# A change to a kernel

A Trainium2 kernel in raw Bass. Each change is traced through the code before it is run; then its result is given, and at the end why.

## The inputs

From the reference program:

~~~python
kernel_name = 'mk_xattn_ffn_d1_seqx_r8_e438d3'
~~~

The reference program's inputs, by name, type and shape:

~~~text
x: float32 [64, 64, 128]
ctx_1024: float32 [64, 64, 128]
mask_BxS2_ff1: float32 [64, 64]
L0_xattn_Wq: float32 [128, 128]
L0_xattn_bq: float32 [128]
L0_xattn_Wk: float32 [128, 128]
L0_xattn_bk: float32 [128]
L0_xattn_Wv: float32 [128, 128]
L0_xattn_bv: float32 [128]
L0_xattn_Wo: float32 [128, 128]
L0_xattn_bo: float32 [128]
L0_ffn_gate_w: float32 [128, 8]
L0_ffn_c_fc: float32 [8, 128, 512]
L0_ffn_fc_bias: float32 [8, 1, 512]
L0_ffn_c_proj: float32 [8, 512, 128]
L0_ffn_proj_bias: float32 [8, 1, 128]
~~~

## The kernel

This version passes the check below. Parts that the changes do not touch are left out, as marked.

~~~python
from contextlib import ExitStack
import concourse.bass as bass
import numpy as np
from concourse import mybir
F32 = mybir.dt.float32
F32R = mybir.dt.float32r
BF16 = mybir.dt.bfloat16
I32 = mybir.dt.int32
U32 = mybir.dt.uint32
ALU = mybir.AluOpType
ACT = mybir.ActivationFunctionType
AX = mybir.AxisListType
P = 128
# ... lines 14 to 16 left out
def wait_before(engine, sem, value, met):
    if not isinstance(value, int):
        value = engine.compute_val(value)
    engine.wait_ge(met, 1)
    engine.wait_ge(sem, value)
def wait_later(engine, sem, value):
    if not isinstance(value, int) or value > 0:
        engine.wait_ge(sem, value)
class Chain:
    def __init__(self, engine, sem, per, turn):
        self.engine, self.sem, self.per, self.base, self.k = engine, sem, per, turn * per, 0
    def step(self, instruction):
        self.k += 1
        instruction.then_inc(self.sem, 1)
        self.engine.wait_ge(self.sem, self.base + self.k)
    def mark(self, instruction):
        self.k += 1
        instruction.then_inc(self.sem, 1)
    def end(self):
        assert self.k == self.per, (self.k, self.per)
def xattn_moe(nc, x, ctx_in, mask, wq, bq, wk, bk, wv, bv, wo, bo, gate_w, c_fc, fc_bias, c_proj, proj_bias, out):
    B, S, D = x.shape
    E, _, HID = c_fc.shape
    N = B * S
    H, DH = 16, D // 16
# ... lines 42 to 46 left out
    CAP = int(1.25 * N * 2 / E)
    J = CAP // P
    HC = HID // P
    LINE = 2 * N
    ROW = D + 3
    SCALE = float(np.float32(1.0) / np.sqrt(np.float32(DH)))
    LOOPS = (GROUPS - 2) // 2
    assert S == 64 and D == P and CAP == J * P and GROUPS % 2 == 0 and E == 8
# ... lines 55 to 57 left out
    lines = nc.dram_tensor("lines", [E * LINE, ROW], F32, kind="Internal").ap()
    lines_fill = lines.rearrange("(e l) r -> e l r", e=E)[:, N:N + CAP, :].rearrange("e (p j) r -> p e (j r)", p=P)
    out_rows = out.rearrange("b s d -> (b s) d")
    with ExitStack() as stack:
        def sb(name, shape, dt=F32):
            return stack.enter_context(nc.sbuf_tensor(name, shape, dt))
        def sem(name):
            return stack.enter_context(nc.semaphore(name))
        bank = [stack.enter_context(nc.psum_tensor(f"bank{i}", [P, 512], F32)) for i in range(8)]
        score_bank, pt_bank, r_bank, o_bank, misc_a, misc_b = bank[0:2], bank[2], bank[3], bank[4:6], bank[6], bank[7]
# ... lines 68 to 70 left out
        before = sb("before", [P, P], BF16)
# ... lines 72 to 75 left out
        slot = sb("slot", [P, J])
# ... lines 77 to 82 left out
        w_in = sb("w_in", [P, 4, D])
        wq_s, wk_s, wv_s, wo_s = (w_in[:, i, :] for i in range(4))
        gate_s = sb("gate_s", [P, E])
        cols = sb("cols", [P, 3])
        q_scale = sb("q_scale", [P, 2])
        q_bias = sb("q_bias", [P, 2])
        bo_b = sb("bo_b", [P, D])
        out_bias = sb("out_bias", [P, D])
# ... lines 91 to 95 left out
        pj_b = sb("pj_b", [P, E, D])
        res = sb("res", [P, TILES, D])
# ... lines 98 to 100 left out
        ctx_s = [sb(f"ctx_s{i}", [P, TG, D]) for i in range(2)]
        xn = [sb(f"xn{i}", [P, TG, D]) for i in range(2)]
# ... lines 103 to 130 left out
        place = sb("place", [P, TG, 2, E])
        place_f = sb("place_f", [P, TG, 2])
        start_i = sb("start_i", [P, E], I32)
        n_first = sb("n_first", [P, E])
        n_all = sb("n_all", [P, E])
        first_f = sb("first_f", [P, E])
        xs = [sb(f"xs{i}", [P, J, ROW]) for i in range(2)]
        fc_s = [sb(f"fc_s{i}", [P, HID]) for i in range(2)]
        pj_s = [sb(f"pj_s{i}", [P, HC, D]) for i in range(2)]
        xsT = [[sb(f"xsT{i}_{part}", [P, CAP], F32R) for part in ("high", "low")] for i in range(2)]
        fc_r = [[sb(f"fc_r{i}_{part}", [P, HID], F32R) for part in ("high", "low")] for i in range(2)]
        hT = sb("hT", [P, HC, CAP])
        y_s = [k_blk[0][:, 0:3, :].rearrange("p a b -> p (a b)")[:, 0:CAP].rearrange("p (j d) -> p j d", d=D),
               k_blk[0][:, 4:7, :].rearrange("p a b -> p (a b)")[:, 0:CAP].rearrange("p (j d) -> p j d", d=D)]
        y_at = [sb(f"y_at{i}", [P, J], I32) for i in range(2)]
# ... lines 146 to 152 stand in the diff
            scores_done top_done shifted exp_done sum_step recip_done probsT_done probsT_copied
            heads_done recipT_copied o_scaled o_joined res_done ln2_step rstd2_done row_done
            route_step chosen_done gap_exp place_step scattered0 scattered1
            window_step start_done xs_loaded0 xs_loaded1 fc_loaded0 fc_loaded1 pj_loaded0 pj_loaded1
            xsT_done xsT_step xsT_split fc_step fc_split up_done gelu_done down_done slot_step y_done y_step y_scattered0 y_scattered1
            stored""".split()
        s = {n: sem(n) for n in names}
        x_loaded0, ln1_step = s["x_loaded0"], s["ln1_step"]
# ... lines 161 to 166 stand in the diff
        MIDDLE = dict(logits=0, choose=1, exp_gap=2, cT=0, xT=1, k=1, q=2, join1=2, attn=3, v=4, ranks=2, place=3, residual=5,
                      join0=6, normalise2=6, x2T=7)
        LAST = dict(logits=0, choose=1, exp_gap=2, ranks=1, place=2, join1=1, attn=2, residual=4, normalise2=5, x2T=5,
                    join0=6, logits1=6, choose1=7, ranks1=7)
        def groups(engine, body):
            body(0, 0, 0, True, False)
            body(1, 0, 1, False, False)
            with engine.Fori(1, GROUPS // 2 - 1) as i:
                body(2 * i, i, 0, False, False)
                body(2 * i + 1, i, 1, False, False)
            body(GROUPS - 2, GROUPS // 2 - 1, 0, False, False)
            body(GROUPS - 1, GROUPS // 2 - 1, 1, False, True)
        def experts(engine, body):
            body(0, 0, 0, False)
            body(1, 0, 1, False)
# ... lines 182 to 188 left out
        def _(sp):
            def load_ctx(g, par):
                sp.dma_start(ctx_s[par][:, :, :], ctx_v[:, bass.ds(g * TG, TG), :]).then_inc(ctx_loaded[par], 16)
            def store_residual(g):
                wait_before(sp, s["res_done"], g + 1, s["consts_made"])
                sp.dma_start(out_v[:, bass.ds(g * TG, TG), :], res[:, bass.ds(g * TG, TG), :]).then_inc(s["stored"], 16)
            def place_keys(g, par):
                wait_before(sp, s["k_copied"], g + 1, s["consts_made"])
                for pair in range(PAIRS):
                    r = slice(2 * DH * pair, 2 * DH * (pair + 1))
                    sp.dma_start(k_blk[par][r, pair, :], kT[r, :]).then_inc(k_placed[par], 16)
            load_ctx(0, 0)
            sp.dma_start(res[:, 0:TG, :], x_v[:, 0:TG, :]).then_inc(x_loaded0, 16)
            sp.dma_start(wk_s, wk).then_inc(s["wk_loaded"], 16)
            for i, w in ((0, wq), (2, wv), (3, wo)):
                sp.dma_start(w_in[:, i, :], w).then_inc(s["w_loaded"], 16)
            sp.dma_start(res[:, TG:TILES, :], x_v[:, TG:TILES, :]).then_inc(s["x_loaded"], 16)
            load_ctx(1, 1)
            sp.wait_ge(s["consts_made"], 1)
            sp.wait_ge(s["keys_cleared0"], 1)
            place_keys(0, 0)
            sp.dma_start(fc_b[:, :], fc_bias).then_inc(s["ffn_loaded"], 16)
            sp.dma_start(pj_b[:, :, :], proj_bias.rearrange("e a d -> a e d").to_broadcast([P, E, D])).then_inc(s["ffn_loaded"], 16)
            sp.wait_ge(s["fill_made"], 2)
            for e in range(E):
                sp.dma_start(lines_fill[:, e, :], fill[:, :, :].rearrange("p j r -> p (j r)")).then_inc(s["filled"], 16)
            def body(g, half, par, first, last):
                if not (last or first):
                    wait_before(sp, s["cT_done"], g, s["consts_made"])
                    load_ctx(g + 1, 1 - par)
                if not last:
                    if not first:
                        wait_before(sp, s["scores_done"], BG * g, s["consts_made"])
# ... lines 222 to 224 left out
            groups(sp, body)
            store_residual(GROUPS - 1)
            def load_weights(e, par):
                sp.dma_start(fc_s[par][:, :], c_fc.rearrange("e d h -> d e h")[:, bass.ds(e, 1), :].rearrange("d e h -> d (e h)")
                             ).then_inc(fc_loaded[par], 16)
                sp.dma_start(pj_s[par][:, :, :], c_proj.rearrange("e (c p) d -> p e c d", p=P)[:, bass.ds(e, 1), :, :]
                             .rearrange("p e c d -> p (e c) d")).then_inc(pj_loaded[par], 16)
            def window_start(e):
                return sp.value_load(start_i[0:1, bass.ds(e, 1)], min_val=0, max_val=E * LINE - CAP)
            def load_window(par, start):
                sp.dma_start(xs[par][:, :, :].rearrange("p j r -> p (j r)"),
                             lines[bass.ds(start, CAP), :].rearrange("(p j) r -> p (j r)", p=P)).then_inc(xs_loaded[par], 16)
            load_weights(0, 0)
            load_weights(1, 1)
            sp.wait_ge(s["start_done"], 1)
# ... lines 240 to 247 stand in the diff
                    wait_before(sp, s["down_done"], J * (e + 1), s["consts_made"])
                    load_weights(e + 2, par)
                    wait_before(sp, s["slot_step"], SLOT_STEPS * (e + 1), s["consts_made"])
                    wait_before(sp, s["xsT_done"], 3 * (e + 1), s["consts_made"])
                    load_window(par, window_start(e + 2))
            sp.wait_ge(s["stored"], 16 * GROUPS)
        @block.gpsimd
        def _(pool):
            pool.memset(ident[:, :], 0.0).then_inc(s["consts_made"], 1)
            pool.memset(before[:, :], 1.0).then_inc(s["consts_made"], 1)
            pool.wait_ge(s["consts_made"], 2)
            pool.affine_select(out=ident[:, :], in_=ident[:, :], compare_op=ALU.not_equal, fill=1.0, base=0,
                               pattern=[[-1, P]], channel_multiplier=1).then_inc(s["consts_made"], 1)
            pool.affine_select(out=before[:, :], in_=before[:, :], compare_op=ALU.is_gt, fill=0.0, base=0,
                               pattern=[[1, P]], channel_multiplier=-1).then_inc(s["consts_made"], 1)
# ... lines 263 to 266 left out
            def rstd(variance, half, out_, n, gate, done):
                pool.tensor_tensor(half, variance, eps_t[:, 0:n], ALU.add).then_inc(s["rstd1_half"], 1)
                pool.wait_ge(s["rstd1_half"], gate)
                pool.tensor_tensor(out_, half, half_t[:, 0:n], ALU.pow).then_inc(done, 1)
            def normalise1(g, par, loop=True):
                wait_later(pool, s["xT_done"], g - 1)
                x_g = res[:, bass.ds(g * TG, TG), :]
                m, q = (a[:, bass.ds(g * TG, TG)].rearrange("p (t b) -> p t b", b=1).to_broadcast([P, TG, D]) for a in (mean1, rstd1))
# ... lines 275 to 277 left out
            def bias_residual(g, read=False):
                if not read:
                    wait_before(pool, s["centred"], g, s["consts_made"])
                r = res[:, bass.ds(g * TG, TG), :]
                pool.tensor_tensor(r, r, out_bias[:, :].rearrange("p (a d) -> p a d", a=1).to_broadcast([P, TG, D]), ALU.add).then_inc(s["biased"], 1)
# ... lines 283 to 291 left out
            pool.iota(slot[:, :], pattern=[[1, J]], base=0, channel_multiplier=J, allow_small_or_imprecise_dtypes=True)
# ... lines 293 to 296 left out
            for i in range(3):
                pool.dma_start(mask_rows[i:i + 1, :, :], mask_p[:, i, :]).then_inc(s["mask_placed"], 16)
# ... lines 299 to 301 left out
            pool.memset(fill[:, :, D + 2:D + 3], NOWHERE).then_inc(s["fill_made"], 1)
# ... lines 303 to 306 left out
            def route(g, half, par, tiles=range(TG)):
                wait_before(pool, s["place_step"], PLACE_STEPS * (g + 1), s["consts_made"])
                for t in tiles:
                    for k in range(2):
                        pool.indirect_dma_start(
                            lines, bass.IndirectOffsetOnAxis(ap=rows_at[par][:, t, k:k + 1], axis=0), row[par][:, t, :], None,
# ... lines 313 to 320 left out
            def spread(n, k):
                wait_later(pool, s["heads_done"], n - 1)
                pool.wait_ge(s["inverted"], n + 1)
                pool.tensor_tensor(recip_rows[k % 2][:, :, :, :].rearrange("p a h c -> p a (h c)"),
                                   recip[:, k % 4, :].rearrange("p (a b) -> p a b", b=1).to_broadcast([P, PAIRS, 2 * DH]),
                                   half_rows[:, :, :].rearrange("p (b h) c -> p b (h c)", b=1).to_broadcast([P, PAIRS, 2 * DH]),
                                   ALU.mult).then_inc(s["recip_done"], 1)
            def body(g, half, par, first, last):
                at = LAST if last else MIDDLE
                for b in range(BG):
                    n = BG * g + b
                    spread(n, b)
                    if b >= TG and not (isinstance(g, int) and g < 2):
                        route(g - 2, half - 1, par, (b - TG,))
                    if not (isinstance(g, int) and g + 2 >= GROUPS):
                        if b == 0:
                            normalise1(g + 2, par)
                        if b == 1:
                            if first:
                                pool.wait_ge(s["out_bias_done"], 2)
# ... lines 341 to 346 left out
                    if isinstance(g, int) and g == 1 and b == BG - 1:
# ... lines 348 to 355 left out
            def scatter(e, half, par, last):
                pool.wait_ge(s["slot_step"], SLOT_STEPS * (e + 1))
                wait_later(pool, y_scattered[1 - par], 16 * J * (half + par))
                for j in range(J):
                    if j % 4 == 0:
                        wait_before(pool, s["y_done"], 3 * e + j // 4 + 1, s["consts_made"])
                    pool.indirect_dma_start(
                        out_rows, bass.IndirectOffsetOnAxis(ap=y_at[par][:, j:j + 1], axis=0), y_s[par][:, j, :], None,
                        bounds_check=N - 1, oob_is_err=False, compute_op=ALU.add).then_inc(y_scattered[par], 16)
            pool.wait_ge(s["stored"], 16 * GROUPS)
            experts(pool, scatter)
            for par in range(2):
                pool.wait_ge(y_scattered[par], 16 * J * E // 2)
        @block.scalar
        def _(act):
# ... lines 371 to 378 stand in the diff
                act.wait_ge(s["cT_done"], g + 1)
                wait_later(act, s["v_done"], g)
                copy(cT[:, :], misc_a[:, :], s["cT_copied"])
            def copy_xT(g):
                act.wait_ge(s["xT_done"], g + 1)
                wait_later(act, s["q_done"], g)
                copy(xT[:, :], misc_b[:, :], s["xT_copied"])
            def copy_k(g, half, par):
                act.wait_ge(s["k_done"], g + 1)
                wait_later(act, k_placed[1 - par], 16 * PAIRS * (half if par == 0 else half + 1))
                copy(kT[:, :], misc_a[:, :], s["k_copied"], bias=cols[:, 1:2])
            def copy_q(g, par):
                act.wait_ge(s["q_done"], g + 1)
                for h2 in range(2):
                    copy(q_blk[par][:, :, h2, :], misc_a[:, :].rearrange("p (b q) -> p b q", b=BG), s["q_copied"],
                         bias=q_bias[:, h2:h2 + 1], scale=q_scale[:, h2:h2 + 1])
            def copy_v(g, par):
                act.wait_ge(s["v_done"], g + 1)
                for pp in range(2):
                    r = slice(S * pp, S * (pp + 1))
                    copy(v_blk[par][r, :, :, pp, :].rearrange("k b j c -> k (b j) c"),
                         misc_a[r, :].rearrange("k (a c) -> k a c", c=2 * DH), s["v_copied"])
# ... lines 401 to 410 left out
                if not first:
                    act.wait_ge(s["o_scaled"], quad)
                copy(rT[:, :], r_bank[:, :], s["recipT_copied"])
            def copy_x2T(g):
                act.wait_ge(s["x2T_done"], g + 1)
                wait_later(act, s["logits_done"], g)
                copy(x2T[:, :], misc_a[:, :], s["x2T_copied"])
            def normalise2(g, half, par):
                act.wait_ge(s["rstd2_done"], g + 1)
                wait_later(act, scattered[par], 16 * 2 * TG * half)
                for t in range(TG):
                    last = act.activation(row[par][:, t, 0:D], res[:, bass.ds(g * TG + t, 1), :].rearrange("p a d -> p (a d)"),
                                          ACT.Identity, bias=rstd2[:, 3, t:t + 1], scale=rstd2[:, 1, t:t + 1])
                last.then_inc(s["row_done"], 1)
            def exp_gap(g):
# ... lines 426 to 433 stand in the diff
            act.wait_ge(s["values_cleared"], 2)
            copy_v(0, 0)
            for n in range(AHEAD):
                exp(n, n)
            def body(g, half, par, first, last):
                for b in range(BG):
                    n = BG * g + b
                    at = LAST if last else MIDDLE
                    if b == 1 and not first:
                        copy_recipT(2 * g - 1, False)
                    if b == 5:
                        copy_recipT(2 * g, first)
                    copy_probsT(n, b, first)
                    if b == at["exp_gap"] and not (isinstance(g, int) and g < 2):
                        exp_gap(g - 2)
                    if not (last and b >= BG - AHEAD):
                        exp(n + AHEAD, b + AHEAD)
                    if not last:
# ... lines 452 to 455 left out
                        if b == at["k"]:
                            copy_k(g + 1, half if par == 0 else half + 1, 1 - par)
# ... lines 458 to 461 left out
                    if not first:
                        if b == at["normalise2"]:
                            normalise2(g - 1, half if par == 1 else half - 1, 1 - par)
# ... lines 465 to 473 left out
            def gelus(e, half, par, last):
                act.wait_ge(s["bias_done"], e + 1)
                for c in range(HC):
                    for i, (a, b) in enumerate(((0, 512), (512, 1024), (1024, CAP))):
# ... lines 478 to 482 left out
        def _(dve):
            v = nc.vector
            v.memset(mask_rows[:, :, :], 0.0).then_inc(s["setup"], 1)
            def ln1(t0, t1, turn):
# ... lines 487 to 489 left out
                ch.step(v.tensor_tensor(m, st[:, :, 1], st[:, :, 4], ALU.add))
# ... lines 491 to 493 left out
                ch.step(v.tensor_tensor(var, st[:, :, 2], st[:, :, 5], ALU.add))
                ch.step(v.tensor_scalar(var, var, 1.0 / D, None, ALU.mult))
                ch.step(v.tensor_tensor(var, var, tmp, ALU.add))
                ch.end()
            dve.wait_ge(x_loaded0, 16)
            for t in range(TG):
                v.bn_stats(stats[:, t, :], res[:, t, :]).then_inc(s["stats_done"], 1)
            dve.wait_ge(s["stats_done"], TG)
            ln1(0, TG, 0)
            dve.wait_ge(s["rstd1_done"], 1)
            for t in range(TG):
                last = v.tensor_scalar(xn[0][:, t, :], res[:, t, :], mean1[:, t:t + 1], rstd1[:, t:t + 1], ALU.subtract, ALU.mult)
            last.then_inc(s["xn_done"], 1)
            dve.wait_ge(s["consts_made"], 5)
            v.reduce_sum(q_scale[:, :], ident[:, :].rearrange("p (a h d) -> p h a d", h=2, d=DH), AX.XY).then_inc(s["out_bias_done"], 1)
# ... lines 509 to 515 stand in the diff
            mch.step(v.tensor_scalar(mask_f[:, 0, :], mask_f[:, 0, :], -1.0e30, None, ALU.mult))
            mch.step(v.tensor_copy(mask_p[:, 0, :], mask_f[:, 0, :]))
            mch.step(v.tensor_tensor(mask_f[:, 1, :], mask_f[:, 0, :], mask_p[:, 0, :], ALU.subtract))
            mch.step(v.tensor_copy(mask_p[:, 1, :], mask_f[:, 1, :]))
            mch.step(v.tensor_tensor(mask_f[:, 0, :], mask_f[:, 1, :], mask_p[:, 1, :], ALU.subtract))
            v.tensor_copy(mask_p[:, 2, :], mask_f[:, 0, :]).then_inc(s["setup"], 1)
            v.memset(three_ones[:, :], 0.0).then_inc(s["ones_made"], 1)
            dve.wait_ge(s["ones_made"], 1)
            v.memset(three_ones[0:3, :], 1.0).then_inc(s["ones_made"], 1)
            v.memset(half_rows[:, :, :], 0.0).then_inc(s["heads_made"], 1)
            dve.wait_ge(s["heads_made"], 1)
            for h2 in range(2):
                v.memset(half_rows[S * h2:S * (h2 + 1), h2, :], 1.0).then_inc(s["heads_made"], 1)
            dve.wait_ge(s["heads_made"], 3)
            dve.wait_ge(s["x_loaded"], 16)
            for t in range(TG, TILES):
# ... lines 532 to 539 stand in the diff
                v.reduce_max(top[:, k % 4, :], sc, AX.X).then_inc(s["top_done"], 1)
            def shift(n, k):
                sc = score_bank[k % 2][:, :].rearrange("p (a k) -> p a k", k=S)
                wait_later(dve, s["probsT_done"], n - 3)
                dve.wait_ge(s["top_done"], n + 1)
                v.tensor_tensor(probs[k % 4][:, :, :], sc,
                                top[:, k % 4, :].rearrange("p (a b) -> p a b", b=1).to_broadcast([P, PAIRS, S]),
                                ALU.subtract).then_inc(s["shifted"], 1)
            def sums(n, k):
                dve.wait_ge(s["exp_done"], n + 1)
                v.reduce_sum(total[:, k % 4, :], probs[k % 4][:, :, :], AX.X).then_inc(s["sum_step"], 1)
            def invert(n, k):
                dve.wait_ge(s["sum_step"], n + 1)
                v.reciprocal(recip[:, k % 4, :], total[:, k % 4, :]).then_inc(s["inverted"], 1)
            def scale_heads(quad, q2):
                dve.wait_ge(s["recipT_copied"], quad + 1)
                v.tensor_tensor(o_mul[q2][:, :, :, :].rearrange("p b h q -> p (b h q)"), o_bank[q2][:, :], rT[:, :], ALU.mult).then_inc(s["o_scaled"], 1)
            def join_heads(quad, par, q2):
                dve.wait_ge(s["o_scaled"], quad + 1)
                v.tensor_tensor(oT[par][:, q2 * 256:(q2 + 1) * 256].rearrange("p (b q) -> p b q", b=4),
                                o_mul[q2][:, :, 0, :], o_mul[q2][:, :, 1, :], ALU.add).then_inc(s["o_joined"], 1)
            def residual(g):
                dve.wait_ge(s["attn_done"], g + 2)
                dve.wait_ge(s["biased"], g + 1)
                r = res[:, bass.ds(g * TG, TG), :]
                v.tensor_tensor(r, misc_b[:, :].rearrange("p (t d) -> p t d", t=TG), r, ALU.add).then_inc(s["res_done"], 1)
            def statistics(g):
                wait_before(dve, s["res_done"], g + 1, s["setup"])
                for t in range(TG):
                    v.bn_stats(stats2[:, t, :], res[:, bass.ds(g * TG + t, 1), :].rearrange("p a d -> p (a d)")).then_inc(s["ln2_step"], 1)
# ... lines 570 to 573 left out
            def read_logits(g):
                dve.wait_ge(s["logits_done"], g + 1)
                v.tensor_copy(logits[:, :, :].rearrange("p t e -> p (t e)"), misc_b[:, 0:TG * E]).then_inc(s["route_step"], 1)
# ... lines 577 to 584 left out
            def choose(g):
                dve.wait_ge(s["route_step"], ROUTE_STEPS * g + 1 + 2 * TG)
                wait_later(dve, s["ranks_done"], g)
                v.tensor_tensor(chosen[:, :, :, :],
                                best_at[:, :, 0:2].rearrange("p t (k a) -> p t k a", a=1).to_broadcast([P, TG, 2, E]),
                                iota8[:, :].rearrange("p (a b e) -> p a b e", a=1, b=1).to_broadcast([P, TG, 2, E]),
                                ALU.is_equal).then_inc(s["route_step"], 1)
                v.tensor_tensor(gap[:, 0, :], best[:, :, 1], best[:, :, 0], ALU.subtract).then_inc(s["chosen_done"], 1)
            def sign_choice(g):
                dve.wait_ge(s["route_step"], ROUTE_STEPS * g + 2 + 2 * TG)
                v.tensor_tensor(signed[:, :, :, :].rearrange("p t k e -> p t (k e)"), chosen[:, :, :, :].rearrange("p t k e -> p t (k e)"),
                                sign[:, :, :].rearrange("p k e -> p (k e)").rearrange("p (a c) -> p a c", a=1).to_broadcast([P, TG, 2 * E]),
                                ALU.mult).then_inc(s["route_step"], 1)
            nr = next_row[:, :, :].rearrange("p k e -> p (k e)")
            def rows_by_expert(g):
                dve.wait_ge(s["ranks_done"], g + 1)
                v.tensor_tensor(place[:, :, :, :].rearrange("p t k e -> p t (k e)"),
                                misc_b[:, 0:TG * 2 * E].rearrange("p (t c) -> p t c", t=TG),
                                nr.rearrange("p (a c) -> p a c", a=1).to_broadcast([P, TG, 2 * E]), ALU.add).then_inc(s["place_step"], 1)
                dve.wait_ge(s["place_step"], PLACE_STEPS * g + 1)
                v.tensor_tensor(nr, misc_b[:, TG * 2 * E:(TG + 1) * 2 * E], nr, ALU.add).then_inc(s["place_step"], 1)
            def rows_of_choice(g):
                v.tensor_tensor(place[:, :, :, :], place[:, :, :, :], chosen[:, :, :, :], ALU.mult).then_inc(s["place_step"], 1)
            def sum_rows(g):
# ... lines 609 to 611 left out
                v.tensor_scalar(gap[:, 2, :], gap[:, 1, :], 1.0, None, ALU.add).then_inc(s["place_step"], 1)
            def first_weight(g, par):
                dve.wait_ge(s["place_step"], PLACE_STEPS * g + 5)
                v.tensor_copy(rows_at[par][:, :, :], place_f[:, :, :])
                v.reciprocal(row[par][:, :, D], gap[:, 2, :]).then_inc(s["place_step"], 1)
            def second_weight(g, par):
                dve.wait_ge(s["place_step"], PLACE_STEPS * g + 6)
                v.tensor_copy(row[par][:, :, D + 2], number[:, bass.ds(g * TG, TG)])
                v.tensor_tensor(row[par][:, :, D + 1], row[par][:, :, D], gap[:, 1, :], ALU.mult).then_inc(s["place_step"], 1)
            def residual_at_once(g):
                residual(g)
                statistics(g)
                mean_variance(g)
            def choose_at_once(g):
                read_logits(g)
                best_logits(g)
                best_experts(g)
                choose(g)
                sign_choice(g)
            def place_at_once(g, par):
                rows_by_expert(g)
                rows_of_choice(g)
                sum_rows(g)
                first_weight(g, par)
                second_weight(g, par)
# ... lines 637 to 642 stand in the diff
                    at = LAST if last else MIDDLE
                    more = not (last and b >= BG - AHEAD)
                    late = not (isinstance(g, int) and g < 2)
                    chain = {} if last else dict(choose=at["choose"] + 1, place=at["place"] + 1, residual=at["residual"])
                    choosing = late and b == chain.get("choose")
                    placing = late and b == chain.get("place")
                    adding = not first and b == chain.get("residual")
                    if more:
                        top_of(n + AHEAD, b + AHEAD)
                    if b == at["join1"] + 1 and not first:
                        join_heads(2 * g - 1, 1 - par, 1)
                    if b == at["join0"] + 1:
                        join_heads(2 * g, par, 0)
                    if adding:
                        residual(g - 1)
# ... lines 658 to 668 left out
                    if more:
                        shift(n + AHEAD, b + AHEAD)
# ... lines 671 to 707 left out
            wch.step(v.tensor_scalar(first_f[:, :], middle[:, :], -float(CAP), None, ALU.add))
            wch.step(v.tensor_scalar(n_all[:, :], next_row[:, 0, :], 1.0, None, ALU.add))
# ... lines 710 to 713 left out
            wch.step(v.tensor_tensor(n_all[:, :], n_all[:, :], n_first[:, :], ALU.add))
            wch.end()
            def split_weights(e, half, par):
                high, low = (part[:, :] for part in fc_r[par])
                dve.wait_ge(fc_loaded[par], 16 * (half + 1))
                v.tensor_copy(high, fc_s[par][:, :]).then_inc(s["fc_step"], 1)
                v.tensor_copy(fc_e[par][:, :], fc_b[:, bass.ds(e * HC, HC)]).then_inc(s["bias_done"], 1)
                dve.wait_ge(s["fc_step"], e + 1)
                v.tensor_tensor(low, fc_s[par][:, :], high, ALU.subtract).then_inc(s["fc_split"], 1)
            def split_tokens(e, par, i):
                a, b = 512 * i, min(512 * (i + 1), CAP)
                high, low = (part[:, a:b] for part in xsT[par])
                dve.wait_ge(s["xsT_done"], 3 * e + i + 1)
                wait_later(dve, s["up_done"], 3 * HC * (e - 1))
                v.tensor_copy(high, bank[4 + i % 2][:, 0:b - a]).then_inc(s["xsT_step"], 1)
                dve.wait_ge(s["xsT_step"], 3 * e + i + 1)
                v.tensor_tensor(low, bank[4 + i % 2][:, 0:b - a], high, ALU.subtract).then_inc(s["xsT_split"], 1)
            def weigh(e, par, i):
                j0, j1 = 4 * i, min(4 * i + 4, J)
                n = j1 - j0
                dve.wait_ge(s["down_done"], J * e + j1)
                v.tensor_tensor(y_s[par][:, j0:j1, :], bank[6 + i % 2][:, 0:n * D].rearrange("p (j d) -> p j d", j=n),
                                pj_b[:, bass.ds(e, 1), :].to_broadcast([P, n, D]), ALU.add).then_inc(s["y_step"], 1)
                dve.wait_ge(s["y_step"], 3 * e + i + 1)
                v.tensor_tensor(y_s[par][:, j0:j1, :], y_s[par][:, j0:j1, :],
# ... lines 739 to 744 stand in the diff
                ch = Chain(dve, s["slot_step"], SLOT_STEPS, e)
                ch.mark(v.tensor_scalar(sel, slot[:, :], n_first[:, bass.ds(e, 1)], None, ALU.is_lt))
                ch.mark(v.tensor_scalar(none, slot[:, :], n_all[:, bass.ds(e, 1)], NOWHERE, ALU.is_ge, ALU.mult))
                ch.step(v.tensor_tensor(diff, w0, w1, ALU.subtract))
                ch.step(v.tensor_tensor(diff, diff, sel, ALU.mult))
                ch.mark(v.tensor_tensor(slot_w[par][:, :], diff, w1, ALU.add))
                ch.mark(v.tensor_tensor(y_at[par][:, :], num, none, ALU.add))
                dve.wait_ge(s["slot_step"], ch.base + SLOT_STEPS)
                ch.end()
            def expert(e, half, par, last):
                weigh_slots(e, half, par)
                if not last:
                    nh = half if par == 0 else half + 1
                    split_weights(e + 1, nh, 1 - par)
                    split_tokens(e + 1, 1 - par, 0)
# ... lines 760 to 771 left out
        def _(pe):
            mm = nc.tensor.matmul
            def transposed(dst, src, done):
                for t in range(TG):
                    last = nc.tensor.transpose(dst[:, t * P:(t + 1) * P], src[:, t, 0:D], ident[:, :])
# ... lines 777 to 780 left out
            def task_xT(g, par):
                pe.wait_ge(s["xn_done"], g + 1)
                transposed(misc_b, xn[par], s["xT_done"])
            def task_k(g):
                pe.wait_ge(s["cT_copied"], g + 1)
                mm(misc_a[:, :], wk_s, cT[:, :], start=True, stop=True).then_inc(s["k_done"], 1)
            def task_q(g):
                pe.wait_ge(s["xT_copied"], g + 1)
                pe.wait_ge(s["k_copied"], g + 1)
                mm(misc_a[:, :], wq_s, xT[:, :], start=True, stop=True).then_inc(s["q_done"], 1)
            def task_v(g):
                pe.wait_ge(s["q_copied"], 2 * (g + 1))
                w = wv_s.rearrange("p (j a c) -> p j a c", a=2, c=2 * DH)
                for b in range(BG):
                    for pp in range(2):
                        last = mm(misc_a[S * pp:S * (pp + 1), b * S:(b + 1) * S].rearrange("k (j c) -> k j c", j=TG),
                                  cT[:, b * S:(b + 1) * S], w[:, :, pp, :], start=True, stop=True)
                last.then_inc(s["v_done"], 1)
            def task_attn(g, par):
                pe.wait_ge(s["o_joined"], 2 * (g + 1))
                for t in range(TG):
                    last = mm(misc_b[:, t * D:(t + 1) * D], oT[par][:, t * P:(t + 1) * P], wo_s, start=True, stop=True)
                last.then_inc(s["attn_done"], 1)
            def task_x2T(g, par):
                pe.wait_ge(s["row_done"], g + 1)
                transposed(misc_a, row[par], s["x2T_done"])
            def task_logits(g):
                pe.wait_ge(s["x2T_copied"], g + 1)
                pe.wait_ge(s["res_done"], g + 1)
                for t in range(TG):
                    for h in range(2):
                        last = mm(misc_b[S * h:S * (h + 1), t * E:(t + 1) * E], x2T[:, t * P + S * h:t * P + S * (h + 1)], gate_s[:, :],
                                  start=True, stop=True)
                last.then_inc(s["logits_done"], 1)
            def task_ranks(g):
                pe.wait_ge(s["route_step"], ROUTE_STEPS * (g + 1))
                c = 2 * E
                sg = signed[:, :, :, :].rearrange("p t k e -> p (t k e)")
                mm(misc_b[:, 0:TG * c], before[:, :], sg, start=True, stop=False, skip_group_check=True)
                for d in range(1, TG):
                    mm(misc_b[:, d * c:TG * c], all_ones[:, :], sg[:, 0:(TG - d) * c], start=False, stop=False, skip_group_check=True)
                for t in range(TG):
                    last = mm(misc_b[:, TG * c:(TG + 1) * c], all_ones[:, :], sg[:, t * c:(t + 1) * c],
                              start=False, stop=t == TG - 1, skip_group_check=True)
                last.then_inc(s["ranks_done"], 1)
            def scores(n, b, par):
                wait_later(pe, s["shifted"], n - 1)
                m = mask_rows[:, bass.ds(n, 1), :].to_broadcast([P, PAIRS, S])
                bank_ = score_bank[b % 2][:, :].rearrange("p (a k) -> p a k", k=S)
                mm(bank_, three_ones[:, :], m, start=True, stop=False)
                mm(bank_, q_blk[par][:, b, :, :].rearrange("p h q -> p (h q)"), k_blk[par][:, :, b * S:(b + 1) * S],
                   start=False, stop=True).then_inc(s["scores_done"], 1)
            def group_placed(half, par):
                pe.wait_ge(s["q_copied"], 2 * (2 * half + par + 1))
                pe.wait_ge(k_placed[par], 16 * PAIRS * (half + 1))
# ... lines 836 to 843 left out
            def heads(n, b, par, quad):
                pe.wait_ge(s["probsT_copied"], n + 1)
                q, into = b % 4, o_bank[b // 4]
                if q == 0:
                    wait_later(pe, s["o_scaled"], quad - 1)
                    wait_later(pe, s["recipT_copied"], quad)
                for j in range(4):
                    mm(into[32 * j:32 * (j + 1), q * P:(q + 1) * P], v_blk[par][:, b, j, :, :].rearrange("k a c -> k (a c)"),
                       pT[b % 2][:, j * P:(j + 1) * P], start=True, stop=True)
                pe.wait_ge(s["recip_done"], n + 1)
                nc.tensor.transpose(r_bank[:, q * P:(q + 1) * P], recip_rows[b % 2][:, :, :, :].rearrange("p a h c -> p (a h c)"),
                                    ident[:, :]).then_inc(s["heads_done"], 1)
            pe.wait_ge(s["consts_made"], 5)
            task_cT(0, 0, 1)
            pe.wait_ge(s["wk_loaded"], 16)
            task_k(0)
# ... lines 860 to 874 stand in the diff
                    n = BG * g + b
                    if b < BG - AHEAD - 1:
                        scores(n + AHEAD + 1, b + AHEAD + 1, par)
                    elif not last:
                        if b == BG - AHEAD - 1:
                            group_placed(nh, np_)
                        scores(n + AHEAD + 1, b + AHEAD + 1 - BG, np_)
                    transpose_probs(n, b, first)
                    if b == 0:
                        if not first:
                            heads(n - 1, BG - 1, 1 - par, None)
                    else:
                        heads(n - 1, b - 1, par, 2 * g + (b - 1) // 4)
                    at = LAST if last else MIDDLE
                    late = not (isinstance(g, int) and g < 2)
                    if b == at["logits"] and late:
# ... lines 891 to 896 stand in the diff
                            if first:
                                pe.wait_ge(s["out_bias_done"], 2)
                            wait_later(pe, s["route_step"], ROUTE_STEPS * (g - 2) + 1)
                            task_xT(g + 1, 1 - par)
                        if b == at["k"]:
                            task_k(g + 1)
                        if b == at["q"]:
                            task_q(g + 1)
                        if b == at["v"]:
                            task_v(g + 1)
                    if b == at["ranks"] and late:
                        if not last:
                            pe.wait_ge(s["xT_copied"], g + 2)
                        task_ranks(g - 2)
                    if b == at["attn"] and not first:
# ... lines 912 to 914 left out
                        task_attn(g - 1, 1 - par)
                    if b == at["x2T"] and not first:
                        pe.wait_ge(s["v_copied"], 2 * (g + 1) if last else 2 * (g + 2))
                        task_x2T(g - 1, 1 - par)
                    if last and b == at["logits1"]:
                        task_logits(g - 1)
                    if last and b == at["ranks1"]:
                        task_ranks(g - 1)
            groups(pe, body)
            heads(BG * GROUPS - 1, BG - 1, 1, None)
            g = GROUPS - 1
            pe.wait_ge(s["place_step"], PLACE_STEPS * g)
            task_attn(g, 1)
            task_x2T(g, 1)
            pe.wait_ge(s["res_done"], g + 1)
# ... lines 930 to 936 stand in the diff
                last.then_inc(s["xsT_done"], 1)
            def up(e, par):
                pe.wait_ge(s["fc_split"], e + 1)
                for c in range(HC):
                    for i, (a, b) in enumerate(((0, 512), (512, 1024), (1024, CAP))):
                        u = 3 * c + i
                        if c == 0:
                            pe.wait_ge(s["xsT_split"], 3 * e + i + 1)
                        if u >= 4:
                            pe.wait_ge(s["gelu_done"], 3 * HC * e + u - 3)
                        for k, (w, t) in enumerate(((0, 0), (0, 1), (1, 0))):
                            last = mm(bank[u % 4][:, 0:b - a], fc_r[par][w][:, c * P:(c + 1) * P], xsT[par][t][:, a:b], start=k == 0, stop=k == 2)
                        last.then_inc(s["up_done"], 1)
            def down(e, par, tiles):
                for j in tiles:
# ... lines 952 to 957 left out
                    for c in range(HC):
                        last = mm(bank[6 + (j // 4) % 2][:, (j % 4) * D:(j % 4 + 1) * D], hT[:, c, j * P:(j + 1) * P], pj_s[par][:, c, :],
                                  start=c == 0, stop=c == HC - 1)
                    last.then_inc(s["down_done"], 1)
            def expert(e, half, par, last):
                nh = half if par == 0 else half + 1
# ... lines 964 to 967 left out
                pe.wait_ge(pj_loaded[par], 16 * (half + 1))
# ... lines 969 to 971 left out
                down(e, par, range(4, J))
# ... lines 973 to 995 left out
~~~

## The check

Each version is built for the chip and then run in the instruction-level simulator with its race detector on. The run must end, and the outputs must be finite and agree with the reference within bounds. A version can fail by a data race, a semaphore race, a deadlock, NaN or inf, wrong values, a read of memory that it has not written, or a refusal by the build. The simulator fills memory that was never written with NaN and refuses most reads of bytes that still belong to an earlier tile. The race detector takes semaphore waits and drains, with what follows from them, as order. Queue order serves between TensorE's matmuls and transposes, except in the row-tile case below; on another engine it does not order a compute instruction's write after an earlier compute instruction's read, whatever the distance. It also counts as data races, when nothing orders them, two engines on one PSUM bank and 32-partition quadrant, reads included; two matmuls from different row tiles of one tiling mode into one bank and quadrant; and two Pool instructions in which different Q7 cores both read or both write the same 16 partitions, the cores being counted from each operand's start partition. A wait on an engine's compute instruction covers its earlier compute instructions. Most reads of SBUF or PSUM bytes last written under another tensor's name are refused, padding included.

## Change 1, to the kernel above

~~~diff
--- before.py
+++ after.py
@@ -146,7 +146,7 @@
         slot_w = [sb(f"slot_w{i}", [P, J]) for i in range(2)]
         slot_t = sb("slot_t", [P, 4, J])
         fill = xs[0]
-        names = """w_loaded wk_loaded small_loaded x_loaded0 x_loaded ctx_loaded0 ctx_loaded1 k_placed0 k_placed1 mask_placed stats_done ones_made
+        names = """bo_loaded gate_loaded w_loaded wk_loaded small_loaded x_loaded0 x_loaded ctx_loaded0 ctx_loaded1 k_placed0 k_placed1 mask_placed stats_done ones_made
             consts_made fill_made filled setup v_bias_done out_bias_done heads_made inverted ln1_step rstd1_half rstd1_done rstd2_half centred
             xn_done xT_done cT_done k_done q_done v_done attn_done x2T_done logits_done ranks_done bias_done ffn_loaded keys_cleared0 keys_cleared1 values_cleared
             xT_copied cT_copied k_copied q_copied v_copied x2T_copied biased
@@ -161,6 +161,7 @@
         ctx_loaded, k_placed = [s["ctx_loaded0"], s["ctx_loaded1"]], [s["k_placed0"], s["k_placed1"]]
         scattered, xs_loaded = [s["scattered0"], s["scattered1"]], [s["xs_loaded0"], s["xs_loaded1"]]
         fc_loaded, pj_loaded = [s["fc_loaded0"], s["fc_loaded1"]], [s["pj_loaded0"], s["pj_loaded1"]]
+        piece_loaded = [sem(f"piece_loaded{i}") for i in range(2)]
         y_scattered = [s["y_scattered0"], s["y_scattered1"]]
         AHEAD = 2
         LN1_STEPS, LN2_STEPS, ROUTE_STEPS, PLACE_STEPS, WINDOW_STEPS, SLOT_STEPS = 7, 8, 11, 7, 6, 6
@@ -240,8 +241,10 @@
             starts = [window_start(e) for e in range(2)]
             for par in range(2):
                 sp.wait_ge(scattered[par], 16 * 2 * TG * GROUPS // 2)
-            for par in range(2):
-                load_window(par, starts[par])
+            for i, (j0, j1) in enumerate(((0, 4), (4, 8), (8, J))):
+                sp.dma_start(xs[0][:, j0:j1, :], lines[bass.ds(starts[0], CAP), :].rearrange("(p j) r -> p j r", p=P)[:, j0:j1, :]
+                             ).then_inc(s["xs_loaded0"] if i == 2 else piece_loaded[i], 16)
+            load_window(1, starts[1])
             with sp.Fori(0, E // 2 - 1) as i:
                 for par in range(2):
                     e = 2 * i + par
@@ -371,8 +374,6 @@
             for i, b_ in enumerate((bq, bk, bv)):
                 act.dma_start(cols[:, i:i + 1], b_.rearrange("(p a) -> p a", a=1)).then_inc(s["small_loaded"], 16)
             act.dma_start(mask_in[:, :], mask).then_inc(s["small_loaded"], 16)
-            act.dma_start(bo_b[:, :], bo.rearrange("(a d) -> a d", a=1).to_broadcast([P, D])).then_inc(s["small_loaded"], 16)
-            act.dma_start(gate_s[:, :], gate_w).then_inc(s["small_loaded"], 16)
             def copy(dst, src, done, **bias):
                 act.activation(dst, src, ACT.Identity, **bias).then_inc(done, 1)
             def copy_cT(g):
@@ -426,8 +427,10 @@
                 act.wait_ge(s["chosen_done"], g + 1)
                 act.activation(gap[:, 1, :], gap[:, 0, :], ACT.Exp).then_inc(s["gap_exp"], 1)
             copy_cT(0)
-            act.wait_ge(s["small_loaded"], 16 * 6)
+            act.wait_ge(s["small_loaded"], 16 * 4)
             copy_k(0, 0, 0)
+            act.dma_start(bo_b[:, :], bo.rearrange("(a d) -> a d", a=1).to_broadcast([P, D])).then_inc(s["bo_loaded"], 16)
+            act.dma_start(gate_s[:, :], gate_w).then_inc(s["gate_loaded"], 16)
             copy_xT(0)
             act.wait_ge(s["setup"], 3)
             copy_q(0, 0)
@@ -509,7 +512,7 @@
             dve.wait_ge(s["out_bias_done"], 1)
             v.tensor_scalar(q_scale[:, :], q_scale[:, :], SCALE, None, ALU.mult).then_inc(s["setup"], 1)
             dve.wait_ge(s["setup"], 2)
-            dve.wait_ge(s["small_loaded"], 16 * 6)
+            dve.wait_ge(s["small_loaded"], 16 * 4)
             v.tensor_scalar(q_bias[:, :], q_scale[:, :], cols[:, 0:1], None, ALU.mult).then_inc(s["setup"], 1)
             mch = Chain(dve, s["window_step"], 6, 0)
             mch.step(v.tensor_scalar(mask_f[:, 0, :], mask_in[:, :], -1.0, 1.0, ALU.mult, ALU.add))
@@ -532,8 +535,6 @@
                 v.bn_stats(stats[:, t, :], res[:, t, :]).then_inc(s["stats_done"], 1)
             dve.wait_ge(s["stats_done"], TILES)
             ln1(TG, TILES, 1)
-            dve.wait_ge(s["attn_done"], 1)
-            v.tensor_tensor(out_bias[:, :], misc_b[:, 0:D], bo_b[:, :], ALU.add).then_inc(s["out_bias_done"], 1)
             def top_of(n, k):
                 dve.wait_ge(s["scores_done"], n + 1)
                 sc = score_bank[k % 2][:, :].rearrange("p (a k) -> p a k", k=S)
@@ -637,6 +638,9 @@
             for n in range(AHEAD):
                 top_of(n, n)
                 shift(n, n)
+            dve.wait_ge(s["attn_done"], 1)
+            dve.wait_ge(s["bo_loaded"], 16)
+            v.tensor_tensor(out_bias[:, :], misc_b[:, 0:D], bo_b[:, :], ALU.add).then_inc(s["out_bias_done"], 1)
             def body(g, half, par, first, last):
                 for b in range(BG):
                     n = BG * g + b
@@ -739,6 +743,9 @@
                                 slot_w[par][:, j0:j1].rearrange("p (j a) -> p j a", a=1).to_broadcast([P, n, D]), ALU.mult).then_inc(s["y_done"], 1)
             def weigh_slots(e, half, par):
                 wait_later(dve, y_scattered[par], 16 * J * half)
+                if isinstance(e, int) and e == 0:
+                    for piece in piece_loaded:
+                        dve.wait_ge(piece, 16)
                 dve.wait_ge(xs_loaded[par], 16 * (half + 1))
                 w0, w1, num = (xs[par][:, :, D + i] for i in range(3))
                 sel, diff, none = (slot_t[:, i, :] for i in range(3))
@@ -860,15 +867,16 @@
             task_xT(0, 0)
             pe.wait_ge(s["w_loaded"], 16 * 3)
             task_q(0)
-            task_v(0)
-            pe.wait_ge(s["small_loaded"], 16 * 6)
-            mm(misc_b[:, 0:D], cols[:, 2:3].to_broadcast([P, P]), wo_s, start=True, stop=True).then_inc(s["attn_done"], 1)
-            pe.wait_ge(s["v_copied"], 2)
             pe.wait_ge(s["ones_made"], 2)
             pe.wait_ge(s["mask_placed"], 48)
             group_placed(0, 0)
-            for n in range(AHEAD + 1):
+            for n in range(AHEAD):
                 scores(n, n, 0)
+            task_v(0)
+            pe.wait_ge(s["small_loaded"], 16 * 4)
+            mm(misc_b[:, 0:D], cols[:, 2:3].to_broadcast([P, P]), wo_s, start=True, stop=True).then_inc(s["attn_done"], 1)
+            scores(AHEAD, AHEAD, 0)
+            pe.wait_ge(s["gate_loaded"], 16)
             def body(g, half, par, first, last):
                 nh, np_ = (half, 1) if par == 0 else (half + 1, 0)
                 for b in range(BG):
@@ -891,6 +899,7 @@
                         task_logits(g - 2)
                     if not last:
                         if b == at["cT"]:
+                            pe.wait_ge(s["v_copied"], 2 * (g + 1))
                             wait_later(pe, s["x2T_copied"], g - 1)
                             task_cT(g + 1, 1 - par, nh + 1)
                         if b == at["xT"]:
@@ -930,7 +939,10 @@
             task_logits(g)
             task_ranks(g)
             def slots_T(e, half, par, i):
-                pe.wait_ge(xs_loaded[par], 16 * (half + 1))
+                if isinstance(e, int) and e == 0 and i < 2:
+                    pe.wait_ge(piece_loaded[i], 16)
+                else:
+                    pe.wait_ge(xs_loaded[par], 16 * (half + 1))
                 wait_later(pe, s["xsT_split"], 3 * e + (1 if i == 2 else 0))
                 for j in range(4 * i, min(4 * i + 4, J)):
                     last = nc.tensor.transpose(bank[4 + i % 2][:, (j - 4 * i) * P:(j - 4 * i + 1) * P], xs[par][:, j, 0:D], ident[:, :])
~~~

### Trace

1. The hunks, in order.
   - `names` gains `bo_loaded` and `gate_loaded`.
   - `piece_loaded` adds two semaphores.
   - SP splits the first window load into `xs[0]` into three DMAs over j 0–4, 4–8 and 8–J. The last increments `xs_loaded0`, the others `piece_loaded[0]` and `piece_loaded[1]`.
   - ACT moves the `bo_b` and `gate_s` loads to after `copy_k(0, 0, 0)`, each on its own semaphore, and its `small_loaded` wait drops from 96 to 64.
   - DVE drops its `small_loaded` wait to 64. Its `out_bias` add moves behind the first `top_of`/`shift` pairs and gains a `bo_loaded` wait.
   - `weigh_slots` waits on both pieces for e = 0.
   - PE issues `scores(0)` and `scores(1)` before `task_v(0)`, and moves the `v_copied` wait into the `cT` slot of the body.
   - `slots_T` waits on a piece for e = 0 and i < 2.

2. Counts on `small_loaded`. The remaining increments are three `cols` DMAs plus `mask_in`, 4 × 16 = 64. The printed waits on ACT, DVE and PE all ask for `16 * 4`. Because 64 is the total, it means that all four landed; an intermediate value would not, since a DMA's sixteen engine increments arrive independently, as the Trainium skill's DMA page states. Left-out lines may hold another wait on it; nothing printed shows one.

3. Who reads `bo_b` and `gate_s`? `bo_b` is read by the DVE add, now behind `dve.wait_ge(s["bo_loaded"], 16)`. `gate_s` is read by `task_logits` on PE, first in body 2. `pe.wait_ge(s["gate_loaded"], 16)` stands before every body. ACT issues both loads after `copy_k(0,0,0)`, which needs only `k_done` ≥ 1, so they are not held behind `task_v`.

4. PE preamble, by hand. `task_q(0)` waits for `xT_copied` 1 and `k_copied` 1. Then come `ones_made` 2, `mask_placed` 48, and `group_placed(0, 0)`, which wants `q_copied` 2 and `k_placed0` 16·PAIRS. Could one of these depend on `task_v(0)` or on the `out_bias` add? `copy_q` needs `q_done` and `setup` 3. The `setup` and mask chain on DVE stands above the moved add. `place_keys(0, 0)` on SP needs `k_copied` 1 and `keys_cleared0`. Pool's printed wait for `out_bias_done` 2 is in its body at b = 1, after the mask DMAs. The Pool lines just before those DMAs are left out. No cycle appears in the printed lines.

5. `scores(0)` and `scores(1)` write `score_bank[0]` and `score_bank[1]`, with waits on `shifted` of −1 and 0 skipped by `wait_later`. `task_v(0)` writes `misc_a`, which ACT last read in `copy_q`; `pe.wait_ge(s["q_copied"], 2 * (g + 1))` covers that. The bias matmul writes `misc_b`, last read by `copy_xT(0)`; `task_q` already waited for `xT_copied` 1.

6. `scores(2)` reuses `score_bank[0]` and waits for `shifted` ≥ 1. DVE runs top(0), shift(0), top(1), shift(1), and only then waits for `attn_done`. Those need `scores_done` 1 and 2, both issued before `task_v`. So `shifted` reaches 2 without `attn_done`, and both engines proceed. The old DVE placement would have held shift(0) behind `attn_done`; the moved one has no such circle.

7. Is `misc_b` overwritten before the `out_bias` read? In body 0, b = 0, `logits` is not late. At b = 1, `task_xT(1)` is preceded by `pe.wait_ge(s["out_bias_done"], 2)`; the reduce_sum gives 1 and the add gives 2. Pool's `out_bias` use is behind the same value. DVE needs nothing from b = 1 to reach the add, so no hang arises.

8. The removed wait `v_copied` ≥ 2 protected `misc_a` against the next write and `v_blk` against `heads(0)`. The next `misc_a` write is `task_cT(1)` at body 0, b = 0, now behind `v_copied` ≥ 2·(0+1) = 2. `heads(0)` is at b = 1, after it in PE order. The bias matmul, `scores(2)` and `transpose_probs(0)` come earlier and do not touch `misc_a` as printed.

9. Does the repeated wait hang later? Body g asks for 2(g+1). `task_v(g)` runs in body g−1 at b = 4, and ACT copies it twice per group, so body 1 asks for 4 and body 6 for 14. ACT's copy of v(g) needs `v_done` g+1, already issued by PE. ACT's exact slot is left out, but nothing printed puts it behind PE's next body. The last body has no cT; its heads are covered by body 6's `x2T` wait of 2(g+2) = 16. The operand is the same register expression as in `task_q`.

10. ACT order: `copy_v(0,0)` before exp(0) and exp(1). `v_done` needs `task_v`, which does not need exp. `transpose_probs(0)` comes afterwards in the PE body, so this chain ends.

11. Window pieces. The `up` ranges imply 1024 < CAP ≤ 1536, hence J from 9 to 12 and a nonempty third piece. The source `"(p j) r -> p j r"` sliced by j gives the same row-to-slot map as the old flat copy, p·J + j. Destination dim 0 is the 128 partitions, and the later dims stay inside each partition's row. The start registers come from the same `value_load`, and the `scattered` waits still precede all three loads.

12. `slots_T(0)` with i = 0 reads j 0–3 behind piece 0, i = 1 reads 4–7 behind piece 1, and i = 2 reads 8..J−1 behind `xs_loaded0` 16. Could `weigh_slots(0)` read an unlanded piece? It reads every j and waits on all three semaphores. For e = 2 the load adds 16 to `xs_loaded0`, giving 32 = 16·(1+1).

13. Does the e = 2 reload race with a late piece? SP waits for `slot_step` and `xsT_done` 3 first, and both consumers waited on every piece. Expert 0 is called with a Python integer in `body(0, 0, 0, False)`, so the `isinstance` branch in `weigh_slots` is taken.

14. Weighing. Four semaphores are added to roughly a hundred, and no buffer is added. The riskiest access is `task_cT(1)` overwriting `misc_a` after the preamble lost its wait; `pe.wait_ge(s["v_copied"], 2 * (g + 1))` closes it, and the split window is closed by the piece waits. No fault is found in the printed lines; the forecast is a pass.

Verdict before the run: it passes the check (chance of passing: 87 in 100).

### Result

The version passed the check.

## Why change 1 passed

A near version failed with a data race:

~~~text
RaceCondition: Single-core race (core 0)
READ(gate_s) without proper synchronization with prior op WRITE(gate_s) that updates gate_loaded to 16, but this READ only waited on gate_loaded >= 0. The prior op is SDMA packets on HWDGE queue of Activation (qActDynamicHW) engines 0,1,2,3,4,5,6,7,8,9,10,11,12,13,14,15 (#5 on engine 0).
Prior Instruction I-1189 : ACT DMACopy out=[dt.float32@gate_s_set:[[8, 128], [1, 8]]] in=[dt.float32@in_L0_ffn_gate_w_set:[[8, 128], [1, 8]]] queue=qActDynamicHW mode=Copy oob_is_err=True cce_op=AluOpType.bypass single_packet=False ant_dge_precooked=True  update:S[gate_loaded]+=16
[cut]
~~~

From that version to this one:

~~~diff
--- before.py
+++ after.py
@@ -536,7 +536,4 @@
             dve.wait_ge(s["stats_done"], TILES)
             ln1(TG, TILES, 1)
-            dve.wait_ge(s["attn_done"], 1)
-            dve.wait_ge(s["bo_loaded"], 16)
-            v.tensor_tensor(out_bias[:, :], misc_b[:, 0:D], bo_b[:, :], ALU.add).then_inc(s["out_bias_done"], 1)
             def top_of(n, k):
                 dve.wait_ge(s["scores_done"], n + 1)
@@ -642,4 +639,7 @@
                 top_of(n, n)
                 shift(n, n)
+            dve.wait_ge(s["attn_done"], 1)
+            dve.wait_ge(s["bo_loaded"], 16)
+            v.tensor_tensor(out_bias[:, :], misc_b[:, 0:D], bo_b[:, :], ALU.add).then_inc(s["out_bias_done"], 1)
             def body(g, half, par, first, last):
                 for b in range(BG):
@@ -813,6 +813,4 @@
                 transposed(misc_a, row[par], s["x2T_done"])
             def task_logits(g):
-                if isinstance(g, int) and g == 0:
-                    pe.wait_ge(s["gate_loaded"], 16)
                 pe.wait_ge(s["x2T_copied"], g + 1)
                 pe.wait_ge(s["res_done"], g + 1)
@@ -879,4 +877,5 @@
             mm(misc_b[:, 0:D], cols[:, 2:3].to_broadcast([P, P]), wo_s, start=True, stop=True).then_inc(s["attn_done"], 1)
             scores(AHEAD, AHEAD, 0)
+            pe.wait_ge(s["gate_loaded"], 16)
             def body(g, half, par, first, last):
                 nh, np_ = (half, 1) if par == 0 else (half + 1, 0)
~~~

The weakest place is the first read of `gate_s`. The change takes that load out of `small_loaded` and gives it its own semaphore, so PE needs a wait on `gate_loaded` before `task_logits`. The passing version has `pe.wait_ge(s["gate_loaded"], 16)` in the preamble, before every body.

The near version put the wait inside `task_logits`, under `if isinstance(g, int) and g == 0:`. `task_logits(g - 2)` runs only when `late` holds, which excludes Python integers 0 and 1. Group 0's logits are therefore built inside `engine.Fori(1, GROUPS // 2 - 1)`, where `g` is `2 * i`, not an integer. The condition never holds for group 0, and the wait is never emitted. The message agrees: the READ "only waited on gate_loaded >= 0" against the ACT DMA I-1189. The reader is likely a `task_logits` matmul; the printed part does not name it.

The kernel before the change was protected by `pe.wait_ge(s["small_loaded"], 16 * 6)`. The deciding rule comes from the code (a Python test at build time fails on a loop expression), together with the skill's rule that a DMA's data has landed only at its full semaphore count.

On a chip. No chip run of this version is shown, and a pass in the simulator leaves that open.

The trace in hindsight. The forecast was right. Step 3 decided it: the gate wait "stands before every body".

Step 6 is false in "the moved one has no such circle", which implies a circle in the old placement. With this PE order the bias matmul precedes `scores(AHEAD, AHEAD, 0)`, so `attn_done` comes without any `shifted`. The near version had that placement, and its message is a race.

Step 9 is false in its last sentence: `task_q` waits on `g + 1`, and the form `2 * (g + 1)` stands in `task_v`. The forecast did not rest on it.

Steps 4, 9, 12 and 13 rested on left-out lines: Pool before the mask DMAs, ACT's `copy_v` slot, and the call that starts `slots_T` for expert 0. Step 9's "body 6" takes GROUPS as 8, which is not printed. The pass settles these doubts for the simulator only.

To carry over. When a load gets its own semaphore and the wait sits under a Python test on a group index, check which call builds that index; inside this kernel's `Fori` it is not an integer, and the wait can vanish.
